# A change to a kernel

A Trainium2 kernel in raw Bass. Each change is traced through the code before it is run; then its result is given, and at the end why.

## The inputs

From the reference program:

~~~python
kernel_name = 'mk_prb_d1_jaxref_r4_01e920'
_drawn_inputs = setup_inputs
def setup_inputs(seed: int=0):
    np.random.seed(seed)
    _w = jnp.asarray
    def _L0_attn_setup():
        import jax, jax.numpy as jnp
        import numpy as np
        B, N, C = (2, 512, 256)
        H = 16
        D = C // H
        key = jax.random.key(seed)
        ks = jax.random.split(key, 5)
        s = 0.02
        return {'x': jax.random.normal(ks[0], (B, N, C), dtype=jnp.float32), 'qkv_w': jax.random.normal(ks[1], (C, 3 * C), dtype=jnp.float32) * s, 'qkv_b': jax.random.normal(ks[2], (3 * C,), dtype=jnp.float32) * s, 'proj_w': jax.random.normal(ks[3], (C, C), dtype=jnp.float32) * s, 'proj_b': jax.random.normal(ks[4], (C,), dtype=jnp.float32) * s}
    _L0_attn_in = _L0_attn_setup()
    def _L0_ffn_setup():
        import jax, jax.numpy as jnp
        import numpy as np
        DIM = 256
        HIDDEN = 768
        SCALE = 1.0 / 127.0
        def _dequant(w_int, dtype):
            return w_int.astype(dtype) * jnp.asarray(SCALE, dtype)
        key = jax.random.key(seed)
        k_x, k_g, k_u, k_d = jax.random.split(key, 4)
        x = jax.random.normal(k_x, (4, 512, DIM), dtype=jnp.float32)
        w_gate = jax.random.randint(k_g, (HIDDEN, DIM), -127, 128, dtype=jnp.int32)
        w_up = jax.random.randint(k_u, (HIDDEN, DIM), -127, 128, dtype=jnp.int32)
        w_down = jax.random.randint(k_d, (DIM, HIDDEN), -127, 128, dtype=jnp.int32)
        return {'x': x, 'w_gate': w_gate, 'w_up': w_up, 'w_down': w_down}
    _L0_ffn_in = _L0_ffn_setup()
    _d = {'L0_attn_x': _L0_attn_in['x'], 'L0_attn_qkv_w': _L0_attn_in['qkv_w'], 'L0_attn_qkv_b': _L0_attn_in['qkv_b'], 'L0_attn_proj_w': _L0_attn_in['proj_w'], 'L0_attn_proj_b': _L0_attn_in['proj_b'], 'L0_ffn_w_gate': _L0_ffn_in['w_gate'], 'L0_ffn_w_up': _L0_ffn_in['w_up'], 'L0_ffn_w_down': _L0_ffn_in['w_down']}
    _x0 = _d['L0_attn_x']
    _d['L0_attn_x'] = jax.random.normal(jax.random.fold_in(jax.random.key(seed), 1), (8, 512, 256), dtype=_x0.dtype)
    del _x0
    return _d
def setup_inputs(seed=0):
    import zlib
    import numpy as np
    out = dict(_drawn_inputs(seed))
    spreads = {}
    factors = {'L0_attn_qkv_w': 64.0,
     'L0_attn_qkv_b': 64.0,
     'L0_attn_proj_w': 64.0,
     'L0_attn_proj_b': 64.0}
    for name, (base, spread) in spreads.items():
        noise = np.random.default_rng([zlib.crc32(name.encode()), seed]).standard_normal(out[name].shape)
        drawn = base * np.exp(spread * noise) if base else spread * noise
        out[name] = jnp.asarray(drawn.astype(out[name].dtype))
    for name, factor in factors.items():
        out[name] = (out[name] * factor).astype(out[name].dtype)
    return out
~~~

## The kernel

This version passes the check below. Parts that the changes do not touch are left out, as marked.

~~~python
from contextlib import ExitStack
import concourse.bass as bass
from concourse import mybir
F32 = mybir.dt.float32
F32R = mybir.dt.float32r
I32 = mybir.dt.int32
ALU = mybir.AluOpType
ACT = mybir.ActivationFunctionType
AX_X = mybir.AxisListType.X
P = 128
ROWS = 8
TOK = 512
NT = TOK // P
C = 256
KC = C // P
HEADS = 16
HD = C // HEADS
HG = 4
NG = HEADS // HG
PAIRS = HEADS // 2
HID = 768
KH = HID // P
STEPS = NG * NT
LEAD = 6
SCALE = float(HD) ** -0.5
QUANT = 1.0 / 127.0
EPS = 1e-5
HALF = 64
STACK = 3 * HD
WITH_MAX = STACK + 2
DENSE_BANKS = 3
WARM_UP = 8
SPREADS = 2
STACK_LOADS = 8
MAX_DELAY = 1
HIGH_AT = (0, 1)
BUSY_AFTER = {"last": 4, ("o", 3): 4, ("ot", 1): 4}
STEADY = [
    (0, 2, "v", 0, 0),
    (1, 2, "v", 1, 0),
    (2, 0, "up", 4, 0), (2, 1, "max", 1, 0), (2, 2, "o", 3, -1), (2, 2, "gate", 5, 0),
    (3, 0, "ot", 1, -1), (3, 2, "up", 5, 0), (3, 2, "xn", 0, 1),
    (4, 0, "xn", 1, 1), (4, 2, "proj", 0, -1),
    (5, 0, "q", 0, 1), (5, 2, "proj", 1, -1),
    (6, 0, "k", 0, 1), (6, 1, "max", 2, 0), (6, 2, "q", 1, 1),
    (7, 0, "o", 0, 0), (7, 2, "k", 1, 1),
    (8, 2, "down", 0, 0),
    (9, 0, "o", 1, 0), (9, 2, "down", 1, 0),
    (10, 1, "max", 3, 0), (10, 2, "down", 2, 0),
    (11, 0, "gate", 0, 1), (11, 2, "down", 3, 0),
    (12, 0, "up", 0, 1), (12, 2, "gate", 1, 1),
    (13, 0, "up", 1, 1), (13, 2, "o", 2, 0), (13, 2, "gate", 2, 1),
    (14, 0, "up", 2, 1), (14, 1, "max", 0, 1), (14, 2, "gate", 3, 1),
    (15, 0, "up", 3, 1), (15, 2, "ot", 0, 0), (15, 2, "gate", 4, 1),
]
WPREP = ("wgate", "wup", "wdown")
FIRST = [
    (0, 0, "xn", 0, 1), (0, 0, "xn", 1, 1), (1, 0, "q", 0, 1), (1, 2, "k", 0, 1),
    (2, 0, "wgate", 0, 1), (2, 0, "wgate", 1, 1), (2, 0, "wgate", 2, 1),
    (3, 0, "wup", 0, 1), (3, 0, "wup", 1, 1), (3, 0, "wup", 2, 1),
    (4, 0, "wdown", 0, 1), (4, 0, "wdown", 1, 1), (4, 0, "wdown", 2, 1),
    (5, 0, "q", 1, 1), (6, 0, "k", 1, 1),
    (7, 0, "gate", 0, 1), (7, 2, "up", 0, 1),
    (10, 2, "gate", 1, 1), (11, 2, "up", 1, 1),
    (12, 2, "gate", 2, 1), (13, 2, "up", 2, 1), (13, 2, "max", 0, 1),
    (14, 2, "gate", 3, 1),
    (15, 0, "up", 3, 1), (15, 2, "gate", 4, 1),
]
ON_ACT = ("xn", "q", "k", "max", "ot", "gate") + WPREP
ALL = tuple({kind for _, _, kind, _, _ in STEADY + FIRST})
SQUARES_AFTER = ("gate", 1)
DECISION_AFTER = ("max", 0)
STATS_AT = ((8, 0), (8, 2), (9, 0), (9, 2))
AVERAGE_AT = (10, 0)
HIGH_DELAY = 2
SLOTS = 3
class Row:
    def __init__(self, at, like):
        self.at, self.like = at, like
    def has(self, offset):
        return 0 <= self.like + offset < ROWS
def chunks_of(like):
    if like < 0:
        return FIRST
    return [c for c in STEADY if 0 <= like + c[4] < ROWS]
def rows_of(engine, step):
    step(Row(-1, -1))
    step(Row(0, 0))
    with engine.Fori(1, ROWS - 2) as b:
        step(Row(b, 1))
    step(Row(ROWS - 2, ROWS - 2))
    step(Row(ROWS - 1, ROWS - 1))
    step(Row(ROWS, ROWS))
PER_ROW = {kind: sum(c[2] == kind for c in STEADY) for kind in ALL}
def count(row, kinds, chunk=None, kind=None, index=None):
    like = row.like
    mine = chunks_of(like)
    if chunk is None:
        (chunk,) = [c for c in mine if c[2] == kind and c[3] == index]
    total = sum(c[2] in kinds for r in range(-1, like) for c in chunks_of(r))
    total += sum(c[2] in kinds for c in mine[:mine.index(chunk) + 1])
    return total + sum(PER_ROW[kind] for kind in kinds) * (row.at - like)
OFFSET = {c[2:4]: c[4] for c in STEADY}
def of_data(row, offset, kind, index):
    back = offset - OFFSET[kind, index]
    return count(Row(row.at + back, row.like + back), ALL, kind=kind, index=index)
def build(nc, x, qkv_w, qkv_b, proj_w, proj_b, w_gate, w_up, w_down, out):
    x_rows = x.rearrange("b (t p) c -> b p t c", p=P)
    out_rows = out.rearrange("b (t p) c -> b p t c", p=P)
    q_spread = nc.dram_tensor("q_spread", [C, 2, TOK], F32, kind="Internal").ap()
    k_spread = nc.dram_tensor("k_spread", [C, 2, TOK], F32, kind="Internal").ap()
    with ExitStack() as ctx:
        def sb(name, shape, dt=F32):
            return ctx.enter_context(nc.sbuf_tensor(name, shape, dt))
        def ps(name, shape):
            return ctx.enter_context(nc.psum_tensor(name, shape, F32))
        def sem(name):
            return ctx.enter_context(nc.semaphore(name))
        w_qkv = [sb(f"w_qkv{i}", [P, KC, 3 * C], F32R) for i in "hl"]
        w_g = [sb(f"w_g{i}", [P, KC, HID], F32R) for i in "hl"]
        w_u = [sb(f"w_u{i}", [P, KC, HID], F32R) for i in "hl"]
        w_d = [sb(f"w_d{i}", [P, KH, C], F32R) for i in "hl"]
        w_p = [sb(f"w_p{i}", [P, KC, C], F32R) for i in "hl"]
# ... lines 124 to 127 left out
        xn = sb("xn", [P, NT, C])
# ... lines 129 to 133 left out
        xn_t = [sb(f"xn_t{i}", [P, KC, TOK], F32R) for i in "hl"]
        qk_parts = [sb(f"qk_parts{i}", [P, 2, 2, TOK], F32R) for i in range(KC)]
        ot_parts = sb("ot_parts", [P, KC, 2, TOK], F32R)
# ... lines 137 to 149 left out
        hid_t = [sb(f"hid_t{i}", [P, KH, TOK], F32R) for i in "hl"]
# ... lines 151 to 176 left out
        w_low = sem("w_low")
        w_float = sem("w_float")
        squares_done = sem("squares_done")
        squares_sum = sem("squares_sum")
        exact_known = sem("exact_known")
        st_done = sem("st_done")
        exp_done = sem("exp_done")
        s_done = sem("s_done")
        max_done = sem("max_done")
        pv_done = sem("pv_done")
        o_raw_done = sem("o_raw_done")
        inv_done = sem("inv_done")
        dense_done = sem("dense_done")
        act_done = sem("act_done")
        dense_free = sem("dense_free")
        hid_high = sem("hid_high")
        hid_low = sem("hid_low")
        stats_done = sem("stats_done")
        moments_done = sem("moments_done")
        var_done = sem("var_done")
        rstd_done = sem("rstd_done")
        xn_done = sem("xn_done")
        resid_ready = sem("resid_ready")
        block = ctx.enter_context(nc.Block())
        def bank_of(row, chunk):
            return dense[(count(Row(row.like, row.like), ALL, chunk) - 1) % DENSE_BANKS]
        def chunks_at(row, step, slot):
            return [c for c in chunks_of(row.like) if c[:2] == (step, slot)]
        def pair_ahead(row, step, half):
            s = step + LEAD
            if not 0 <= STEPS * row.like + s < STEPS * ROWS:
                return None
            n = 2 * (s % NT) + half
            return s % STEPS // NT, n // NT, n % NT, 2 * (STEPS * row.at + s) + half, s // STEPS
        def score_bank(row, half):
            return st_bank if row.like == -1 and half == 1 else s_bank
        def after_scores(row, step):
            return row.like == ROWS - 1 and step >= STEPS - LEAD
        def transposed_bank(row, step, half):
            return s_bank if after_scores(row, step) and half == 1 else st_bank
        def of_row(row, offset):
            return Row(row.at + offset, row.like + offset)
        def weight_place(kind, i):
            w = {"wgate": w_g, "wup": w_u, "wdown": w_d}[kind]
            if kind == "wdown":
                return w, (slice(None), slice(2 * i, 2 * i + 2), slice(None))
            return w, (slice(None), slice(None), slice(C * i, C * (i + 1)))
        @block.sync
        def _(sp):
            def load_x(at):
                sp.dma_start(xn[:, :, :], x_rows[at]).then_inc(x_in, 16)
            def raw_weight(n, dst, src):
                sp.dma_start(dst, src).then_inc(w_in[n], 16)
            def spread_heads(row, kind, i):
                to, which = (q_spread, 0) if kind == "q" else (k_spread, 1)
                sp.wait_ge(dense_free, count(row, ALL, kind=kind, index=i))
                sp.dma_start(to[P * i:P * (i + 1)], qk_parts[i][:, which, :, :].bitcast(F32)).then_inc(spread[i], 16)
            def heads_spread(row, i):
                sp.wait_ge(bias_in, 48)
                sp.wait_ge(spread[i], 16 * SPREADS * (row.at + 2))
# ... lines 237 to 249 left out
            def step(row):
                if row.like == -1:
                    for half in range(2):
                        tiles = slice(half * NT // 2, (half + 1) * NT // 2)
                        sp.dma_start(xn[:, tiles, :], x_rows[0, :, tiles]).then_inc(x0_in[half], 16)
                    raw_weight(0, raw_qkv, qkv_w.rearrange("(k p) n -> p k n", p=P))
                    sp.dma_start(qk_bias[:, :], qkv_b[0:2 * C].rearrange("(k p) -> p k", p=P),
                                 allow_slow_non_contiguous=True).then_inc(bias_in, 16)
                    raw_weight(2, raw_g.bitcast(I32).rearrange("p (k n) -> p k n", n=C),
                               w_gate.rearrange("(k p) n -> p k n", p=P))
# ... lines 260 to 266 left out
                if row.has(2):
                    sp.wait_ge(dense_done, count(row, ALL, kind="xn", index=1))
                    load_x(row.at + 2)
                if row.has(1):
                    spread_heads(row, "q", 0)
                if row.like == ROWS:
                    for half in range(2):
                        tiles = slice(half * NT // 2, (half + 1) * NT // 2)
                        sp.wait_ge(dense_free, count(row, ALL, kind="proj", index=half))
                        sp.dma_start(out_rows[row.at - 1, :, tiles], resid[:, tiles, :]).then_inc(out_done, 16)
                    sp.wait_ge(out_done, 16 * (row.at + 1))
                elif row.has(-1):
                    sp.wait_ge(dense_free, count(row, ALL, kind="proj", index=1))
                    sp.dma_start(out_rows[row.at - 1], resid[:, :, :]).then_inc(out_done, 16)
                if row.has(1):
# ... lines 282 to 297 left out
        def _(pool):
# ... lines 299 to 306 left out
            def deviation(number):
                pool.wait_ge(moments_done, NT * (number + 1))
                nc.gpsimd.tensor_tensor(rstd[:, :], moments[:, :, 1], eps[:, :], ALU.add).then_inc(var_done, 1)
                pool.wait_ge(var_done, number + 1)
                nc.gpsimd.tensor_tensor(rstd[:, :], rstd[:, :], minus_half[:, :], ALU.pow).then_inc(rstd_done, 1)
            def normalise(number):
                pool.wait_ge(const_pool, 1)
                pool.wait_ge(rstd_done, number + 1)
                for t in range(NT):
                    nc.gpsimd.tensor_scalar(xn[:, t, :], xn[:, t, :], moments[:, t, 0:1], rstd[:, t:t + 1],
                                            ALU.subtract, ALU.mult).then_inc(xn_done, 1)
            def hidden_low(row, chunk):
                n = count(row, ("up",), chunk)
                pool.wait_ge(dense_free, count(row, ALL, chunk))
                pool.wait_ge(hid_high, n)
                m = chunk[3]
                nc.gpsimd.tensor_tensor(hid_t[1][:, m, :], hid[:, m % 2, :], hid_t[0][:, m, :].bitcast(F32),
                                        ALU.subtract).then_inc(hid_low, 1)
            def step(row):
                if row.like == -1:
                    deviation(0)
                    pool.wait_ge(dense_done, count(row, ALL, kind="wup", index=2))
                    nc.gpsimd.memset(v_ones[:, :, :, :], 1.0).then_inc(v_ones_ready, 1)
                for s in range(STEPS):
# ... lines 331 to 345 left out
        def _(act):
            def split_high(n, dst, src):
                act.wait_ge(w_in[n], 16)
                nc.scalar.activation(dst, src, ACT.Copy).then_inc(w_high, 1)
            def exp(row, s, half):
                n = 2 * (STEPS * row.at + s) + half
                act.wait_ge(st_done, n + 1)
                if half == 0 and STEPS * row.like + s >= 2:
                    act.wait_ge(pv_done, STEPS * row.at + s - 1)
                if row.like == 0 and s < 2:
                    act.wait_ge(squares_done, 3)
                nc.scalar.activation(probs[:, s % 2, 2 * half:2 * half + 2, :], transposed_bank(row, s, half)[:, :, :],
                                     ACT.Exp, scale=SCALE).then_inc(exp_done, 1)
            def take(row, chunk):
                _, _, kind, i, offset = chunk
                bank = bank_of(row, chunk)
                act.wait_ge(dense_done, count(row, ALL, chunk))
                if kind == "xn":
                    nc.scalar.activation(xn_t[0][:, i, :], bank[:, :], ACT.Copy).then_inc(act_done, 1)
                elif kind in ("q", "k"):
                    which = 0 if kind == "q" else 1
# ... lines 367 to 370 left out
                    nc.scalar.activation(qk_parts[i][:, which, HIGH_AT[which], :], bank[:, :], ACT.Identity,
                                         bias=qk_bias[:, KC * which + i:KC * which + i + 1]).then_inc(act_done, 1)
                elif kind == "max":
                    if 4 * (row.like + offset) + i >= 1:
                        act.wait_ge(max_in[(i - 1) % NG], 32 * (row.at + (1 if i else 0) + offset))
                    nc.scalar.activation(max_t[0][:, :], bank[0:HG * NT, 0:P], ACT.Copy).then_inc(act_done, 1)
                elif kind == "ot":
                    nc.scalar.activation(ot_parts[:, i, 0, :], bank[:, :], ACT.Copy).then_inc(act_done, 1)
                elif kind == "gate":
                    if count(Row(row.like, row.like), ("gate",), chunk) > 2:
                        two_before = (offset, "up", i - 2) if i >= 2 else (offset - 1, "up", i + KH - 2)
                        act.wait_ge(dense_free, of_data(row, *two_before))
                    nc.scalar.activation(gated[:, i % 2, :], bank[:, :], ACT.Tanh, scale=0.5 * QUANT).then_inc(act_done, 1)
                else:
# ... lines 385 to 387 left out
            def square_lows():
                act.wait_ge(dense_free, count(Row(-1, -1), ALL, kind="wdown", index=2))
                act.wait_ge(w_low, 3)
                for n, w in enumerate((w_g, w_u, w_d)):
                    if n:
                        act.wait_ge(squares_done, n)
                    low = w[1][:, :, :].rearrange("p k n -> p (k n)").bitcast(F32)
                    nc.scalar.activation(raw[:, 0:KH * C], low, ACT.Square,
                                         accum_out=low_squares[:, n:n + 1]).then_inc(squares_done, 1)
            def hidden_high(row, chunk):
                act.wait_ge(dense_free, count(row, ALL, chunk))
                m = chunk[3]
                nc.scalar.activation(hid_t[0][:, m, :], hid[:, m % 2, :], ACT.Copy).then_inc(hid_high, 1)
            def hidden_highs(row, at):
                for r in (of_row(row, -1), row):
                    if -1 <= r.like <= ROWS:
                        before = SLOTS * STEPS * (row.like - r.like) + at - HIGH_DELAY
                        for chunk in chunks_of(r.like):
                            if chunk[2] == "up" and SLOTS * chunk[0] + chunk[1] == before:
                                hidden_high(r, chunk)
            def maxima_taken(row, s, slot):
                if slot == 0:
                    s, slot = s - 1, SLOTS
                return [c for c in chunks_at(row, s, slot - MAX_DELAY) if c[2] == "max"]
            def load_max(row, chunk):
                g = chunk[3]
                act.wait_ge(dense_free, count(row, ALL, chunk))
                for part in range(2):
                    at = STACK + part
                    nc.scalar.dma_start(q_stack[at:at + HALF + 1:HALF, 2 * g:2 * g + 2].bitcast(F32),
                                        max_t[part][:, :].bitcast(F32)).then_inc(max_in[g], 16)
# ... lines 419 to 446 left out
        def _(dve):
            def statistics(t):
                nc.vector.bn_stats(stats[:, t, :], xn[:, t, :]).then_inc(stats_done, 1)
            def statistics_done(number):
                dve.wait_ge(stats_done, NT * (number + 1))
            def normalise_first():
                dve.wait_ge(rstd_done, 1)
                for t in range(NT):
                    nc.vector.tensor_scalar(xn[:, t, :], xn[:, t, :], moments[:, t, 0:1], rstd[:, t:t + 1],
                                            ALU.subtract, ALU.mult).then_inc(xn_done, 1)
            def average():
                for t in range(NT):
                    nc.vector.bn_aggr(moments[:, t, :], stats[:, t, :]).then_inc(moments_done, 1)
            def maxima(row, s, half):
                g, pair, qt, n, ahead = pair_ahead(row, s, half)
                dve.wait_ge(s_done, n + 1)
                nc.vector.tensor_reduce(neg_max[:, g % 2, :, NT * pair + qt], score_bank(row, half)[:, :, :], AX_X,
                                        ALU.max, negate=True).then_inc(max_done, 1)
            def take(row, chunk):
                _, _, kind, i, offset = chunk
                bank = bank_of(row, chunk)
                if kind in ON_ACT:
                    dve.wait_ge(act_done, count(row, ON_ACT, chunk))
                else:
                    dve.wait_ge(dense_done, count(row, ALL, chunk))
                if kind == "xn":
                    nc.vector.tensor_tensor(xn_t[1][:, i, :], bank[:, :], xn_t[0][:, i, :].bitcast(F32),
                                            ALU.subtract).then_inc(dense_free, 1)
                elif kind in ("q", "k"):
                    which = 0 if kind == "q" else 1
                    high = HIGH_AT[which]
                    nc.vector.scalar_tensor_tensor(qk_parts[i][:, which, 1 - high, :], bank[:, :],
                                                   qk_bias[:, KC * which + i:KC * which + i + 1],
                                                   qk_parts[i][:, which, high, :].bitcast(F32),
                                                   ALU.add, ALU.subtract).then_inc(dense_free, 1)
                elif kind == "v":
                    if i == 0 and row.has(-1):
# ... lines 484 to 487 left out
                    for u in range(2):
                        done = nc.vector.tensor_tensor(v_ones[:, 2 * i + u, :, 0:HD],
                                                       bank[:, C * u:C * (u + 1)].rearrange("p (h d) -> p h d", d=HD),
                                                       v_bias[:, :].rearrange("p (h d) -> p h d", d=HD), ALU.add)
                    done.then_inc(dense_free, 1)
                elif kind == "max":
                    nc.vector.tensor_tensor(max_t[1][:, :], bank[0:HG * NT, 0:P], max_t[0][:, :].bitcast(F32),
                                            ALU.subtract).then_inc(dense_free, 1)
                elif kind == "o":
                    heads = bank[:, :].rearrange("p (t h d) -> p t h d", t=NT, h=HG)
                    if 4 * (row.like + offset) + i >= 1:
                        dve.wait_ge(dense_free, count(row, ALL, chunk) - 1)
                    nc.vector.reciprocal(inv_sum[:, :, :], heads[:, :, :, HD]).then_inc(inv_done, 1)
                    dve.wait_ge(inv_done, 4 * (row.at + offset) + i + 1)
                    nc.vector.tensor_tensor(
                        o_norm[:, :, HG * HD * i:HG * HD * (i + 1)].rearrange("p t (h d) -> p t h d", d=HD),
                        heads[:, :, :, 0:HD], inv_sum[:, :, :].unsqueeze(3).broadcast_to([P, NT, HG, HD]),
                        ALU.mult).then_inc(dense_free, 1)
                elif kind == "ot":
                    nc.vector.tensor_tensor(ot_parts[:, i, 1, :], bank[:, :], ot_parts[:, i, 0, :].bitcast(F32),
                                            ALU.subtract).then_inc(dense_free, 1)
                elif kind == "gate":
                    nc.vector.scalar_tensor_tensor(gated[:, i % 2, :], gated[:, i % 2, :], 1.0, bank[:, :], ALU.add,
                                                   ALU.mult).then_inc(dense_free, 1)
                elif kind == "up":
                    n = count(row, ("up",), chunk)
                    if count(Row(row.like, row.like), ("up",), chunk) > 2:
                        dve.wait_ge(hid_high, n - 2)
                        dve.wait_ge(hid_low, n - 2)
                    dve.wait_ge(dense_free, of_data(row, offset, "gate", i))
                    nc.vector.scalar_tensor_tensor(hid[:, i % 2, :], bank[:, :], 0.5 * QUANT ** 3, gated[:, i % 2, :],
                                                   ALU.mult, ALU.mult).then_inc(dense_free, 1)
                elif kind == "down":
                    if i == 0:
                        dve.wait_ge(resid_ready, NT * (row.at + 1))
                    nc.vector.tensor_tensor(resid[:, i, :], bank[:, 0:C], resid[:, i, :],
                                            ALU.add).then_inc(dense_free, 1)
                elif kind == "proj":
                    if i == 0:
                        dve.wait_ge(dense_free, count(of_row(row, -1), ALL, kind="down", index=3))
                    both = resid[:, 2 * i:2 * i + 2, :]
                    nc.vector.tensor_tensor(both, bank[:, :].rearrange("p (t n) -> p t n", t=2), both,
                                            ALU.add).then_inc(dense_free, 1)
                else:
                    w, cols = weight_place(kind, i)
                    nc.vector.tensor_tensor(w[1][cols],
                                            bank[:, :].rearrange("p (a n) -> p a n", a=2),
                                            w[0][cols].bitcast(F32), ALU.subtract).then_inc(dense_free, 1)
            def split_low(n, dst, src, high):
                dve.wait_ge(w_high, n)
                nc.vector.tensor_tensor(dst, src, high.bitcast(F32), ALU.subtract).then_inc(w_low, 1)
            def to_float(n, ints):
                dve.wait_ge(w_in[n], 16)
                nc.vector.tensor_copy(ints, ints.bitcast(I32)).then_inc(w_float, 1)
# ... lines 542 to 554 left out
            def decide():
                dve.wait_ge(squares_sum, 1)
                nc.vector.tensor_scalar(all_exact[:, :], o_bank[0:1, 0:1], 0.0, None,
                                        ALU.is_equal).then_inc(exact_known, 1)
# ... lines 559 to 586 left out
        def _(pe):
            SPLIT = ((0, 0), (1, 0), (0, 1))
            STATIONARY_EXACT = ((0, 0), (0, 1))
            MOVING_EXACT = ((0, 0), (1, 0))
            def scores_t(row, s, half):
# ... lines 592 to 598 left out
                elif after_scores(row, s) and half == 1:
                    pe.wait_ge(max_done, 2 * STEPS * ROWS)
                elif STEPS * row.like + s > 0 or half > 0:
                    pe.wait_ge(exp_done, n)
                else:
                    pe.wait_ge(max_done, 2 * LEAD)
                for r in range(2):
                    rows = slice(HALF * r, HALF * r + WITH_MAX)
                    done = nc.tensor.matmul(transposed_bank(row, s, half)[:, r, :],
                                            k_stack[rows, pair, P * kt:P * (kt + 1)], q_stack[rows, pair, :],
                                            start=True, stop=True, tile_position=(HALF * r, 0))
                done.then_inc(st_done, 1)
            def scores(row, s, half):
                g, p, qt, n, ahead = pair_ahead(row, s, half)
                pair = 2 * g + p
                if p == 0 and qt == 0:
                    pe.wait_ge(stack_in[g], 16 * STACK_LOADS * (row.at + ahead + 1))
                if row.like >= 0:
                    pe.wait_ge(max_done, n)
                elif STEPS * row.like + s + LEAD > 0:
                    pe.wait_ge(max_done, n - 1)
                for r in range(2):
                    rows = slice(HALF * r, HALF * r + STACK)
                    done = nc.tensor.matmul(score_bank(row, half)[:, r, :], q_stack[rows, pair, P * qt:P * (qt + 1)],
                                            k_stack[rows, pair, :], start=True, stop=True, tile_position=(HALF * r, 0))
                done.then_inc(s_done, 1)
            def probs_v(row, s):
                g, kt = (s - 1) % STEPS // NT, (s - 1) % NT
                n = STEPS * row.at + s
                pe.wait_ge(exp_done, 2 * n)
                if s == 1 or s == 1 + NT // 2:
                    pe.wait_ge(dense_free, count(row, ALL, kind="v", index=s // 2))
                if kt == 0 and STEPS * row.like + s > 1:
                    pe.wait_ge(o_raw_done, NG * row.at + s // NT)
                for j in range(HG):
                    done = nc.tensor.matmul(o_bank[32 * j:32 * (j + 1), :], v_ones[:, kt, HG * g + j, :],
                                            probs[:, (s - 1) % 2, j, :], start=kt == 0, stop=kt == NT - 1,
                                            tile_position=(0, 32 * j))
                done.then_inc(pv_done, 1)
            def product(bank, stationary, moving, tiles, parts=SPLIT, moving_low=None):
                for n, (a, b) in enumerate(parts):
                    if b == 1 and moving_low is not None:
                        pe.wait_ge(dense_free, moving_low)
                    for k in range(tiles):
                        done = nc.tensor.matmul(bank, stationary(a, k), moving(b, k), start=n == 0 and k == 0,
                                                stop=n == len(parts) - 1 and k == tiles - 1)
                return done
            def chunk_products(row, chunk, exact):
                _, _, kind, i, offset = chunk
                bank = bank_of(row, chunk)
                n = count(row, ALL, chunk)
                if count(Row(row.like, row.like), ALL, chunk) > DENSE_BANKS:
                    pe.wait_ge(dense_free, n - DENSE_BANKS)
                if kind == "xn":
                    if i == 0:
                        pe.wait_ge(xn_done, NT * (row.at + 2))
                    for t in range(NT):
                        done = nc.tensor.transpose(bank[:, P * t:P * (t + 1)], xn[:, t, P * i:P * (i + 1)], ident[:, :])
                elif kind in ("q", "k"):
                    if kind == "q" and i == 0:
                        pe.wait_ge(act_done, count(row, ON_ACT, kind="xn", index=1))
                    if i == 0 and row.like == -1:
                        pe.wait_ge(w_low, 1 if kind == "q" else 2)
                    base = (0 if kind == "q" else C) + P * i
                    low = count(row, ALL, kind="xn", index=1) if kind == "q" and i == 0 else None
                    done = product(bank[:, :], lambda a, k: w_qkv[a][:, k, base:base + P],
                                   lambda b, k: xn_t[b][:, k, :], KC, moving_low=low)
                elif kind == "v":
                    for u in range(2):
                        t = 2 * i + u
                        done = product(bank[:, C * u:C * (u + 1)], lambda a, k: xn_t[a][:, k, P * t:P * (t + 1)],
                                       lambda b, k: w_qkv[b][:, k, 2 * C:3 * C], KC)
                elif kind == "max":
                    pe.wait_ge(max_done, 2 * NT * (NG * (row.at + offset) + i + 1))
                    done = nc.tensor.transpose(bank[0:HG * NT, 0:P],
                                               neg_max[:, i % 2, :, :].rearrange("p r n -> p (r n)"), ident[:, :])
                elif kind == "o":
                    pe.wait_ge(o_raw_done, NG * (row.at + offset) + i + 1)
                    for t in range(NT):
                        done = nc.tensor.transpose(bank[:, P * t:P * (t + 1)], o_raw[:, P * t:P * (t + 1)], ident[:, :])
                elif kind == "ot":
                    pe.wait_ge(dense_free, of_data(row, offset, "o", 2 * i + 1))
                    for t in range(NT):
                        done = nc.tensor.transpose(bank[:, P * t:P * (t + 1)], o_norm[:, t, P * i:P * (i + 1)],
                                                   ident[:, :])
                elif kind in ("gate", "up"):
                    w = w_g if kind == "gate" else w_u
                    if kind == "gate" and count(Row(row.like, row.like), ("gate",), chunk) == 1:
                        pe.wait_ge(dense_free, count(Row(-1, -1), ALL, kind="wup", index=2))
                    done = product(bank[:, :], lambda a, k: w[a][:, k, P * i:P * (i + 1)],
                                   lambda b, k: xn_t[b][:, k, :], KC, STATIONARY_EXACT if exact else SPLIT)
                elif kind == "down":
                    if i == 0:
                        pe.wait_ge(hid_high, KH * (row.at + 1))
                        pe.wait_ge(hid_low, KH * (row.at + 1))
                    done = product(bank[:, 0:C], lambda a, k: hid_t[a][:, k, P * i:P * (i + 1)],
                                   lambda b, k: w_d[b][:, k, :], KH, MOVING_EXACT if exact else SPLIT)
                elif kind == "proj":
                    if i == 0:
                        pe.wait_ge(dense_free, count(row, ALL, kind="ot", index=1))
                    for u in range(2):
                        t = 2 * i + u
                        done = product(bank[:, C * u:C * (u + 1)], lambda a, k: ot_parts[:, k, a, P * t:P * (t + 1)],
                                       lambda b, k: w_p[b][:, k, :], KC)
                elif kind == "wdown":
                    pe.wait_ge(w_float, 3)
                    d = raw_d.rearrange("p (k n) -> p k n", n=HID)
                    for t in range(4):
                        m, c = 2 * i + t // 2, t % 2
                        done = nc.tensor.transpose(bank[:, P * t:P * (t + 1)], d[:, c, P * m:P * (m + 1)], ident[:, :])
                else:
                    pe.wait_ge(w_float, 1 if kind == "wgate" else 2)
                    w = (raw_g if kind == "wgate" else raw_u).rearrange("p (k n) -> p k n", n=C)
                    for t in range(4):
                        c, m = t // 2, 2 * i + t % 2
                        done = nc.tensor.transpose(bank[:, P * t:P * (t + 1)], w[:, m, P * c:P * (c + 1)], ident[:, :])
                done.then_inc(dense_done, 1)
            def sum_squares():
                pe.wait_ge(squares_done, 3)
                for n in range(3):
                    done = nc.tensor.matmul(o_bank[0:1, 0:1], minus_half[:, 0:1], low_squares[:, n:n + 1],
                                            start=n == 0, stop=n == 2)
                done.then_inc(squares_sum, 1)
            def stay_busy(turns):
                for _ in range(turns):
                    nc.tensor.transpose(st_bank[:, 0, 0:P], ident[:, :], ident[:, :])
            def chunks(row, s, slot, exact):
                for chunk in chunks_at(row, s, slot):
                    chunk_products(row, chunk, exact)
                    if row.like == ROWS:
                        stay_busy(BUSY_AFTER.get(chunk[2:4], 0))
                    if row.like == -1 and chunk[2:4] == ("xn", 1):
                        stay_busy(8)
                    if row.like == -1 and chunk[2:4] == DECISION_AFTER:
                        sum_squares()
            def pairs(row, s, half):
                if row.has(0):
                    scores_t(row, s, half)
                if pair_ahead(row, s, half):
                    scores(row, s, half)
            def step(row, exact):
                for s in range(STEPS):
                    chunks(row, s, 0, exact)
                    pairs(row, s, 0)
                    if 0 < STEPS * row.like + s <= STEPS * ROWS:
                        probs_v(row, s)
                        if row.like == ROWS:
                            stay_busy(BUSY_AFTER["last"])
                    chunks(row, s, 1, exact)
                    pairs(row, s, 1)
                    chunks(row, s, 2, exact)
            def rows_from_0(exact):
                step(Row(0, 0), exact)
                with pe.Fori(1, ROWS - 2) as b:
                    step(Row(b, 1), exact)
                step(Row(ROWS - 2, ROWS - 2), exact)
                step(Row(ROWS - 1, ROWS - 1), exact)
                step(Row(ROWS, ROWS), exact)
# ... lines 757 to 767 left out
_INS = ["L0_attn_x", "L0_attn_qkv_w", "L0_attn_qkv_b", "L0_attn_proj_w", "L0_attn_proj_b",
        "L0_ffn_w_gate", "L0_ffn_w_up", "L0_ffn_w_down"]
def kernel(**inputs):
# ... lines 771 to 776 left out
    for name in _INS:
        a = _np.ascontiguousarray(inputs[name])
        arrays[f"in_{name}"] = a
        args.append(nc.dram_tensor(f"in_{name}", a.shape, _mybir.dt.from_np(a.dtype), kind="ExternalInput").ap())
    out = nc.dram_tensor("out_0", (ROWS, TOK, C), F32, kind="ExternalOutput").ap()
# ... lines 782 to 785 left out
~~~

## The check

Each version is built for the chip and then run in the instruction-level simulator with its race detector on. The run must end, and the outputs must be finite and agree with the reference within bounds. A version can fail by a data race, a semaphore race, a deadlock, NaN or inf, wrong values, a read of memory that it has not written, or a refusal by the build. The simulator fills memory that was never written with NaN and refuses most reads of bytes that still belong to an earlier tile. The race detector takes semaphore waits and drains, with what follows from them, as order. Queue order serves between TensorE's matmuls and transposes, except in the row-tile case below; on another engine it does not order a compute instruction's write after an earlier compute instruction's read, whatever the distance. It also counts as data races, when nothing orders them, two engines on one PSUM bank and 32-partition quadrant, reads included; two matmuls from different row tiles of one tiling mode into one bank and quadrant; and two Pool instructions in which different Q7 cores both read or both write the same 16 partitions, the cores being counted from each operand's start partition. A wait on an engine's compute instruction covers its earlier compute instructions. Most reads of SBUF or PSUM bytes last written under another tensor's name are refused, padding included.

## Change 1, to the kernel above

~~~diff
--- before.py
+++ after.py
@@ -36,23 +36,44 @@
 HIGH_AT = (0, 1)
 BUSY_AFTER = {"last": 4, ("o", 3): 4, ("ot", 1): 4}
 STEADY = [
-    (0, 2, "v", 0, 0),
-    (1, 2, "v", 1, 0),
-    (2, 0, "up", 4, 0), (2, 1, "max", 1, 0), (2, 2, "o", 3, -1), (2, 2, "gate", 5, 0),
-    (3, 0, "ot", 1, -1), (3, 2, "up", 5, 0), (3, 2, "xn", 0, 1),
-    (4, 0, "xn", 1, 1), (4, 2, "proj", 0, -1),
-    (5, 0, "q", 0, 1), (5, 2, "proj", 1, -1),
-    (6, 0, "k", 0, 1), (6, 1, "max", 2, 0), (6, 2, "q", 1, 1),
-    (7, 0, "o", 0, 0), (7, 2, "k", 1, 1),
-    (8, 2, "down", 0, 0),
-    (9, 0, "o", 1, 0), (9, 2, "down", 1, 0),
-    (10, 1, "max", 3, 0), (10, 2, "down", 2, 0),
-    (11, 0, "gate", 0, 1), (11, 2, "down", 3, 0),
-    (12, 0, "up", 0, 1), (12, 2, "gate", 1, 1),
-    (13, 0, "up", 1, 1), (13, 2, "o", 2, 0), (13, 2, "gate", 2, 1),
-    (14, 0, "up", 2, 1), (14, 1, "max", 0, 1), (14, 2, "gate", 3, 1),
-    (15, 0, "up", 3, 1), (15, 2, "ot", 0, 0), (15, 2, "gate", 4, 1),
+    (0, 2, "v", 0, 0), (1, 0, "v", 1, 0),
+    (1, 1, "o", 3, -1), (1, 2, "gate", 4, 0), (2, 0, "up", 4, 0),
+    (2, 1, "max", 1, 0), (2, 2, "ot", 1, -1), (2, 2, "gate", 5, 0), (3, 0, "up", 5, 0),
+    (3, 1, "xn", 0, 1), (3, 2, "xn", 1, 1),
+    (4, 2, "proj", 0, -1), (5, 0, "proj", 1, -1),
+    (5, 1, "o", 0, 0), (5, 2, "q", 0, 1), (6, 0, "k", 0, 1),
+    (6, 1, "max", 2, 0), (6, 2, "q", 1, 1), (7, 0, "k", 1, 1),
+    (8, 2, "down", 0, 0), (9, 0, "down", 1, 0),
+    (9, 1, "o", 1, 0), (10, 1, "max", 3, 0),
+    (10, 2, "down", 2, 0), (11, 0, "down", 3, 0),
+    (11, 2, "gate", 0, 1), (12, 0, "up", 0, 1),
+    (12, 2, "gate", 1, 1), (13, 0, "up", 1, 1),
+    (13, 1, "o", 2, 0), (13, 2, "gate", 2, 1), (14, 0, "up", 2, 1),
+    (14, 1, "max", 0, 1), (14, 2, "gate", 3, 1), (15, 0, "up", 3, 1),
+    (15, 2, "ot", 0, 0),
 ]
+WORK = [
+    (0, 2, "v", 0, 1, 0),
+    (1, 1, "o", 3, None, 0), (1, 2, "gate", 4, None, 0),
+    (2, 1, "max", 1, None, 0), (2, 1, "ot", 1, None, 0), (2, 2, "gate", 5, None, 0),
+    (3, 1, "xn", 0, None, 0), (3, 1, "xn", 1, None, 0), (3, 2, "proj", 0, 0, 0),
+    (4, 2, "proj", 0, 1, 0),
+    (5, 1, "o", 0, None, 0), (5, 2, "q", 0, None, 0),
+    (6, 1, "max", 2, None, 0), (6, 2, "q", 1, None, 0),
+    (7, 2, "down", 0, 0, 0),
+    (8, 2, "down", 0, 1, 0),
+    (9, 1, "o", 1, None, 0), (9, 2, "down", 2, 0, 0),
+    (10, 1, "max", 3, None, 0), (10, 2, "down", 2, 1, 0),
+    (11, 2, "gate", 0, None, 0),
+    (12, 2, "gate", 1, None, 0),
+    (13, 1, "o", 2, None, 0), (13, 2, "gate", 2, None, 0),
+    (14, 1, "max", 0, None, 0), (14, 2, "gate", 3, None, 0),
+    (15, 1, "ot", 0, None, 0), (15, 2, "v", 0, 0, 1),
+]
+TOGETHER = {
+    ("v", 0): ("v", 1), ("q", 0): ("k", 0), ("q", 1): ("k", 1), ("proj", 0): ("proj", 1),
+    ("down", 0): ("down", 1), ("down", 2): ("down", 3), **{("gate", i): ("up", i) for i in range(KH)},
+}
 WPREP = ("wgate", "wup", "wdown")
 FIRST = [
     (0, 0, "xn", 0, 1), (0, 0, "xn", 1, 1), (1, 0, "q", 0, 1), (1, 2, "k", 0, 1),
@@ -61,11 +82,12 @@
     (4, 0, "wdown", 0, 1), (4, 0, "wdown", 1, 1), (4, 0, "wdown", 2, 1),
     (5, 0, "q", 1, 1), (6, 0, "k", 1, 1),
     (7, 0, "gate", 0, 1), (7, 2, "up", 0, 1),
-    (10, 2, "gate", 1, 1), (11, 2, "up", 1, 1),
-    (12, 2, "gate", 2, 1), (13, 2, "up", 2, 1), (13, 2, "max", 0, 1),
-    (14, 2, "gate", 3, 1),
-    (15, 0, "up", 3, 1), (15, 2, "gate", 4, 1),
+    (10, 2, "gate", 1, 1), (11, 0, "up", 1, 1),
+    (12, 2, "gate", 2, 1), (13, 0, "up", 2, 1), (13, 2, "max", 0, 1),
+    (14, 2, "gate", 3, 1), (15, 0, "up", 3, 1),
 ]
+FIRST_WORK = [(s, slot, kind, i, None, 0) for s, slot, kind, i, _ in FIRST if kind not in ("k", "up")]
+FIRST_WORK.append((15, 2, "v", 0, 0, 1))
 ON_ACT = ("xn", "q", "k", "max", "ot", "gate") + WPREP
 ALL = tuple({kind for _, _, kind, _, _ in STEADY + FIRST})
 SQUARES_AFTER = ("gate", 1)
@@ -202,6 +224,8 @@
             return dense[(count(Row(row.like, row.like), ALL, chunk) - 1) % DENSE_BANKS]
         def chunks_at(row, step, slot):
             return [c for c in chunks_of(row.like) if c[:2] == (step, slot)]
+        def named(row, kind, i):
+            return [c for c in chunks_of(row.like) if c[2:4] == (kind, i)]
         def pair_ahead(row, step, half):
             s = step + LEAD
             if not 0 <= STEPS * row.like + s < STEPS * ROWS:
@@ -635,39 +659,85 @@
                                             probs[:, (s - 1) % 2, j, :], start=kt == 0, stop=kt == NT - 1,
                                             tile_position=(0, 32 * j))
                 done.then_inc(pv_done, 1)
-            def product(bank, stationary, moving, tiles, parts=SPLIT, moving_low=None):
-                for n, (a, b) in enumerate(parts):
-                    if b == 1 and moving_low is not None:
-                        pe.wait_ge(dense_free, moving_low)
-                    for k in range(tiles):
-                        done = nc.tensor.matmul(bank, stationary(a, k), moving(b, k), start=n == 0 and k == 0,
-                                                stop=n == len(parts) - 1 and k == tiles - 1)
+            def product(terms, half, low=None):
+                if half is not None:
+                    middle = len(terms) // 2
+                    terms = terms[:middle] if half == 0 else terms[middle:]
+                waited = False
+                for term in terms:
+                    (stationary, moving, bank), first, last, moves_low = term
+                    if low is not None and moves_low and not waited:
+                        pe.wait_ge(dense_free, low)
+                        waited = True
+                    for turn in range(2):
+                        for r in range(2):
+                            c = (r + turn) % 2
+                            rows = slice(HALF * r, HALF * (r + 1))
+                            done = nc.tensor.matmul(bank[c], stationary[c][rows], moving[c][rows],
+                                                    start=first and turn == 0, stop=last and turn == 1,
+                                                    tile_position=(HALF * r, 0))
                 return done
-            def chunk_products(row, chunk, exact):
-                _, _, kind, i, offset = chunk
+            def terms_of(banks, stationary, moving, tiles, parts=SPLIT):
+                return [(([stationary(c, a, k) for c in range(2)], [moving(c, b, k) for c in range(2)], banks),
+                         n == 0 and k == 0, n == len(parts) - 1 and k == tiles - 1, b == 1)
+                        for n, (a, b) in enumerate(parts) for k in range(tiles)]
+            def bank_free(row, chunk):
+                if count(Row(row.like, row.like), ALL, chunk) > DENSE_BANKS:
+                    pe.wait_ge(dense_free, count(row, ALL, chunk) - DENSE_BANKS)
+            def two_chunks(row, kind, i, half, exact):
+                (one,), (two,) = named(row, kind, i), named(row, *TOGETHER[kind, i])
+                banks = [bank_of(row, c) for c in (one, two)]
+                if half != 1:
+                    bank_free(row, two)
+                whole = [b[:, :] for b in banks]
+                low = None
+                if kind == "q":
+                    if i == 0:
+                        pe.wait_ge(act_done, count(row, ON_ACT, kind="xn", index=1))
+                        low = count(row, ALL, kind="xn", index=1)
+                    if i == 0 and row.like == -1:
+                        pe.wait_ge(w_low, 2)
+                    terms = terms_of(whole, lambda c, a, k: w_qkv[a][:, k, C * c + P * i:C * c + P * (i + 1)],
+                                     lambda c, b, k: xn_t[b][:, k, :], KC)
+                elif kind == "v":
+                    terms = []
+                    for u in range(2):
+                        terms += terms_of([b[:, C * u:C * (u + 1)] for b in banks],
+                                          lambda c, a, k: xn_t[a][:, k, P * (2 * c + u):P * (2 * c + u + 1)],
+                                          lambda c, b, k: w_qkv[b][:, k, 2 * C:3 * C], KC)
+                elif kind == "gate":
+                    if row.like == -1 and i == 0:
+                        pe.wait_ge(dense_free, count(row, ALL, kind="wup", index=2))
+                    terms = terms_of(whole, lambda c, a, k: (w_g, w_u)[c][a][:, k, P * i:P * (i + 1)],
+                                     lambda c, b, k: xn_t[b][:, k, :], KC, STATIONARY_EXACT if exact else SPLIT)
+                elif kind == "down":
+                    if i == 0 and half == 0:
+                        pe.wait_ge(hid_high, KH * (row.at + 1))
+                        pe.wait_ge(hid_low, KH * (row.at + 1))
+                    terms = terms_of([b[:, 0:C] for b in banks],
+                                     lambda c, a, k: hid_t[a][:, k, P * (i + c):P * (i + c + 1)],
+                                     lambda c, b, k: w_d[b][:, k, :], KH, MOVING_EXACT if exact else SPLIT)
+                else:
+                    if half == 0:
+                        pe.wait_ge(dense_free, count(row, ALL, kind="ot", index=1))
+                    terms = []
+                    for u in range(2):
+                        terms += terms_of([b[:, C * u:C * (u + 1)] for b in banks],
+                                          lambda c, a, k: ot_parts[:, k, a, P * (2 * c + u):P * (2 * c + u + 1)],
+                                          lambda c, b, k: w_p[b][:, k, :], KC)
+                done = product(terms, half, low)
+                if half != 0:
+                    done.then_inc(dense_done, 2)
+            def transposes(row, kind, i):
+                (chunk,) = named(row, kind, i)
+                offset = chunk[4]
                 bank = bank_of(row, chunk)
-                n = count(row, ALL, chunk)
-                if count(Row(row.like, row.like), ALL, chunk) > DENSE_BANKS:
-                    pe.wait_ge(dense_free, n - DENSE_BANKS)
+                bank_free(row, chunk)
                 if kind == "xn":
                     if i == 0:
                         pe.wait_ge(xn_done, NT * (row.at + 2))
                     for t in range(NT):
                         done = nc.tensor.transpose(bank[:, P * t:P * (t + 1)], xn[:, t, P * i:P * (i + 1)], ident[:, :])
-                elif kind in ("q", "k"):
-                    if kind == "q" and i == 0:
-                        pe.wait_ge(act_done, count(row, ON_ACT, kind="xn", index=1))
-                    if i == 0 and row.like == -1:
-                        pe.wait_ge(w_low, 1 if kind == "q" else 2)
-                    base = (0 if kind == "q" else C) + P * i
-                    low = count(row, ALL, kind="xn", index=1) if kind == "q" and i == 0 else None
-                    done = product(bank[:, :], lambda a, k: w_qkv[a][:, k, base:base + P],
-                                   lambda b, k: xn_t[b][:, k, :], KC, moving_low=low)
-                elif kind == "v":
-                    for u in range(2):
-                        t = 2 * i + u
-                        done = product(bank[:, C * u:C * (u + 1)], lambda a, k: xn_t[a][:, k, P * t:P * (t + 1)],
-                                       lambda b, k: w_qkv[b][:, k, 2 * C:3 * C], KC)
                 elif kind == "max":
                     pe.wait_ge(max_done, 2 * NT * (NG * (row.at + offset) + i + 1))
                     done = nc.tensor.transpose(bank[0:HG * NT, 0:P],
@@ -681,25 +751,6 @@
                     for t in range(NT):
                         done = nc.tensor.transpose(bank[:, P * t:P * (t + 1)], o_norm[:, t, P * i:P * (i + 1)],
                                                    ident[:, :])
-                elif kind in ("gate", "up"):
-                    w = w_g if kind == "gate" else w_u
-                    if kind == "gate" and count(Row(row.like, row.like), ("gate",), chunk) == 1:
-                        pe.wait_ge(dense_free, count(Row(-1, -1), ALL, kind="wup", index=2))
-                    done = product(bank[:, :], lambda a, k: w[a][:, k, P * i:P * (i + 1)],
-                                   lambda b, k: xn_t[b][:, k, :], KC, STATIONARY_EXACT if exact else SPLIT)
-                elif kind == "down":
-                    if i == 0:
-                        pe.wait_ge(hid_high, KH * (row.at + 1))
-                        pe.wait_ge(hid_low, KH * (row.at + 1))
-                    done = product(bank[:, 0:C], lambda a, k: hid_t[a][:, k, P * i:P * (i + 1)],
-                                   lambda b, k: w_d[b][:, k, :], KH, MOVING_EXACT if exact else SPLIT)
-                elif kind == "proj":
-                    if i == 0:
-                        pe.wait_ge(dense_free, count(row, ALL, kind="ot", index=1))
-                    for u in range(2):
-                        t = 2 * i + u
-                        done = product(bank[:, C * u:C * (u + 1)], lambda a, k: ot_parts[:, k, a, P * t:P * (t + 1)],
-                                       lambda b, k: w_p[b][:, k, :], KC)
                 elif kind == "wdown":
                     pe.wait_ge(w_float, 3)
                     d = raw_d.rearrange("p (k n) -> p k n", n=HID)
@@ -723,13 +774,19 @@
                 for _ in range(turns):
                     nc.tensor.transpose(st_bank[:, 0, 0:P], ident[:, :], ident[:, :])
             def chunks(row, s, slot, exact):
-                for chunk in chunks_at(row, s, slot):
-                    chunk_products(row, chunk, exact)
+                for step_at, slot_at, kind, i, half, ahead in (FIRST_WORK if row.like == -1 else WORK):
+                    table = of_row(row, ahead)
+                    if (step_at, slot_at) != (s, slot) or table.like > ROWS or not named(table, kind, i):
+                        continue
+                    if (kind, i) in TOGETHER:
+                        two_chunks(table, kind, i, half, exact)
+                    else:
+                        transposes(table, kind, i)
                     if row.like == ROWS:
-                        stay_busy(BUSY_AFTER.get(chunk[2:4], 0))
-                    if row.like == -1 and chunk[2:4] == ("xn", 1):
+                        stay_busy(BUSY_AFTER.get((kind, i), 0))
+                    if row.like == -1 and (kind, i) == ("xn", 1):
                         stay_busy(8)
-                    if row.like == -1 and chunk[2:4] == DECISION_AFTER:
+                    if row.like == -1 and (kind, i) == DECISION_AFTER:
                         sum_squares()
             def pairs(row, s, half):
                 if row.has(0):
~~~

### Trace

1. The hunks, in order.
   - `STEADY` is reordered. New `WORK` lists PE issue slots with a half and a row-ahead field, and `TOGETHER` pairs chunks.
   - `FIRST` loses `gate 4` and moves some `up` entries. `FIRST_WORK` drops `k` and `up` and appends `("v", 0, 0, 1)`.
   - `named` looks chunks up by kind and index.
   - `product` now takes terms and issues 64-row matmuls into two dense banks with `tile_position=(HALF * r, 0)`. `terms_of`, `bank_free` and `two_chunks` are new. `dense_done` rises by 2 per pair.
   - `chunk_products` becomes `transposes`; its matmul branches are gone.
   - `chunks` walks `WORK`/`FIRST_WORK`.

2. Table order against counts. `STEADY` holds v 2, o 4, max 4, gate 6, up 6, ot 2, xn 2, proj 2, q 2, k 2, down 4, which is 36 per row. 36 mod 3 is 0, so `bank_of` computed from `row.like` still gives the right bank inside `Fori`.
   PE issue order in a middle row is v0+v1, o3, gate4+up4, max1, ot1, gate5+up5, xn0, xn1, proj0+1, o0, q0+k0, max2, q1+k1, down0+1, o1, (half of down2+3), max3, (rest), gate0+up0, and so on to ot0. That matches `STEADY`, except that down2's first half is issued before max3.

3. Does that exception break `dense_done`? If max3 has count n, down2 is n+1 and down3 is n+2. Half 0 runs `bank_free(row, two)`, a wait for `dense_free` at n-1, which is o1's evacuation; o1 has already been issued, so the wait can end. Half 0 increments nothing. max3 raises `dense_done` to n, and half 1 then raises it by 2. The three counts occupy three different banks, so the open down groups are not cleared by max3's transpose. The order holds.

4. The ahead entry: at (15, 2) of a row, `("v", 0, 0, 1)` works on the next row's table. If ot0 of this row has count N, v0 and v1 are N+1 and N+2. `bank_free` waits for N-1, the `up 3` chunk. o3 next has N+3 and waits for N. In row 7 the table has like 8, and `named` finds no `v` there because offset 0 gives 8, outside `ROWS`. In row -1, the ahead `v` follows the `max 0` entry at (13, 2), whose `sum_squares` waits for `squares_done` 3. ACT's `square_lows` waited for `w_low` 3 before those increments, so the printed chain orders PE after three `w_low` increments. What the third one covers lies in left-out lines (prepare). No deadlock shows.

5. The removed waits. `q` with i = 0 formerly waited for `w_low` 1 and `k` for 2; the pair now waits for 2. `gate` 0 keeps its wait on `wup` 2. `down` and `proj` keep theirs, on half 0 only, and half 1 comes later on the same queue. `low` is waited for once, before the first term that reads `xn_t[1]`. Closed.

6. Operands of the new matmuls. `stationary[c][rows]` takes 64 partitions, 0-63 or 64-127, of a [128, 128] slice, and `moving[c][rows]` the same partitions. Row positions 0 and 64 match their start partitions, as the Trainium skill's TensorE page demands of a tile position. Outputs start at partition 0 and span 128, with at most 512 fp32 columns: one bank each. No refusal shows here.

7. Which banks does each matmul of one term write? The lines are:
   `for turn in range(2):` / `for r in range(2):` / `c = (r + turn) % 2` / `matmul(bank[c], stationary[c][rows], moving[c][rows], ...)`.
   - turn 0, r 0: c 0, row tile 0, `bank[0]`, start on the first term.
   - turn 0, r 1: c 1, row tile 64, `bank[1]`, start on the first term.
   - turn 1, r 0: c 1, row tile 0, `bank[1]`, accumulates.
   - turn 1, r 1: c 0, row tile 64, `bank[0]`, accumulates.
   Within a turn the two row tiles hit different banks, so the interleave does avoid a collision between those neighbours.

8. Is anything ordering the second with the third? Both write `bank[1]`, all four quadrants, same columns, from row tile 64 and then row tile 0 of the same 64-row mode. No `wait_ge` stands between them; the only `then_inc` sits on the last matmul of the whole product. The tiles read different partition halves, so nothing in the array holds one for the other. The stated check lets queue order serve between TensorE instructions except across row tiles of one tiling mode in one bank and quadrant. The Trainium skill's PSUM page says likewise that different row tiles cannot access one bank at the same time, that software must synchronise them, and that doing so raises a collision, or silently wrong sums at one or two columns. The same clash joins the first and fourth matmuls on `bank[0]`.

9. Could in-order matmul completion rescue this? The TensorE page reports matmul starts and ends monotone in program order, yet row tiles starting about 4 ns apart; ordered ends do not stop two streams overlapping in one bank. The streams of the second and third matmuls can overlap. It is also an accumulation: the third matmul must add onto what the second wrote into `bank[1]`. The suspicion stands.

10. Does every instance meet it? First trip: row -1, q0+k0 at (1, 0): `KC` = 2 tiles, 3 parts, 6 terms, 24 matmuls into two banks, each bank written by both row tiles. A middle trip, gate and up 0 at (11, 2), has 6 terms under `SPLIT` or 4 with `exact`. The last, proj half 1 in row `ROWS`, has 6 terms. All repeat the pattern, and across terms too: the fourth matmul, row tile 64 on `bank[0]`, precedes the next term's first, row tile 0 on `bank[0]`.

11. Other places that use row tiles. `scores_t` writes `[:, r, :]` and `scores` writes `score_bank(row, half)[:, r, :]`, so r selects separate output planes there; their bank shapes are left out. `probs_v` splits columns, with disjoint partitions, which is another rule. Neither offers an ordering between the matmuls of one `product` call.

12. Evacuation. ACT and DVE wait for `dense_done`, raised by the last matmul of the pair, whose wait covers earlier PE work. Readers therefore come after both banks are finished. This closes.

13. Weighing. Slot order, counts, halves and operand shapes trace cleanly. The cross-row-tile writes into a shared bank are unordered on every schedule and first arise at q0+k0 in the prologue, well before any value could be compared. The forecast is a PSUM data race reported by the detector.

Verdict before the run: it fails with a data race (chance of passing: 4 in 100).

### Result

The version failed with a data race.

~~~text
PsumBankConflict: PSUM bank conflict (core 0): PE WRITE(dense0) and the earlier PE WRITE(dense0) both use PSUM bank 5, partitions 0-31, and nothing orders them: the earlier instruction is PE instruction #50 and engine PE is only synchronized with PE instructions through #40. PSUM collision: two Tensor Engine matmuls from different row tiles (stationary operands at SBUF partitions 64 and 0, tiling mode 64x128) write the same PSUM bank quadrant (partitions 0-127 and 0-127) without ordering. The PE array runs different row tiles of one tiling mode concurrently; on trn2 this is NRT error 1004 (PSUM_COLLISION) at 4 or more fp32 columns per matmul and silently wrong sums at 1-2 columns.
Prior Instruction I-2479 :  PE Matmult out=[dt.float32@dense0_set:[[512, 128], [1, 512]]] in=[dt.float32r@xn_th_set+65536:[[1024, 64], [1, 512]], dt.float32r@w_qkvh_set+98560:[[1536, 64], [1, 128]]] start_tensor_calc=True stop_tensor_calc=False tile_size=(64, 128) tile_position=(64, 0) 
Current Instruction I-2480 :  PE Matmult out=[dt.float32@dense0_set:[[512, 128], [1, 512]]] in=[dt.float32r@xn_th_set:[[1024, 64], [1, 512]], dt.float32r@w_qkvh_set+256:[[1536, 64], [1, 128]]] start_tensor_calc=False stop_tensor_calc=False tile_size=(64, 128) tile_position=(0, 0) 
~~~

## Trying a fix

Step 8 of the trace found it. Message: PE #50 (I-2479) wrote `dense0` (bank 5) at tile position 64 in turn 0; I-2480 adds there at position 0 in turn 1, and PE is synchronised only through #40. Each change of row tile within one tiling mode on one bank and quadrant needs a completed wait or an explicit drain.

~~~diff
--- before.py
+++ after.py
@@ -219,4 +219,5 @@
         rstd_done = sem("rstd_done")
         xn_done = sem("xn_done")
+        turned = sem("turned")
         resid_ready = sem("resid_ready")
         block = ctx.enter_context(nc.Block())
@@ -660,20 +661,31 @@
                                             tile_position=(0, 32 * j))
                 done.then_inc(pv_done, 1)
-            def product(terms, half, low=None):
+            def pair_work(like):
+                return [w for w in (FIRST_WORK if like == -1 else WORK)
+                        if w[2:4] in TOGETHER and named(Row(like + w[5], like + w[5]), *w[2:4])]
+            def turn_number(row, work):
+                total = sum(len(pair_work(r)) for r in range(-1, row.like))
+                total += pair_work(row.like).index(work) + 1
+                return total + sum(w[2:4] in TOGETHER for w in WORK) * (row.at - row.like)
+            def product(terms, half, low, number):
                 if half is not None:
                     middle = len(terms) // 2
                     terms = terms[:middle] if half == 0 else terms[middle:]
                 waited = False
-                for term in terms:
-                    (stationary, moving, bank), first, last, moves_low = term
-                    if low is not None and moves_low and not waited:
-                        pe.wait_ge(dense_free, low)
-                        waited = True
-                    for turn in range(2):
+                turns = (1, 0) if half == 1 else (0, 1)
+                for turn in turns:
+                    if turn != turns[0]:
+                        done.then_inc(turned, 1)
+                        pe.wait_ge(turned, number)
+                    for term in terms:
+                        (stationary, moving, bank), first, last, moves_low = term
+                        if low is not None and moves_low and not waited:
+                            pe.wait_ge(dense_free, low)
+                            waited = True
                         for r in range(2):
                             c = (r + turn) % 2
                             rows = slice(HALF * r, HALF * (r + 1))
                             done = nc.tensor.matmul(bank[c], stationary[c][rows], moving[c][rows],
-                                                    start=first and turn == 0, stop=last and turn == 1,
+                                                    start=first and turn == turns[0], stop=last and turn == turns[1],
                                                     tile_position=(HALF * r, 0))
                 return done
@@ -685,5 +697,5 @@
                 if count(Row(row.like, row.like), ALL, chunk) > DENSE_BANKS:
                     pe.wait_ge(dense_free, count(row, ALL, chunk) - DENSE_BANKS)
-            def two_chunks(row, kind, i, half, exact):
+            def two_chunks(row, kind, i, half, exact, number):
                 (one,), (two,) = named(row, kind, i), named(row, *TOGETHER[kind, i])
                 banks = [bank_of(row, c) for c in (one, two)]
@@ -726,5 +738,5 @@
                                           lambda c, a, k: ot_parts[:, k, a, P * (2 * c + u):P * (2 * c + u + 1)],
                                           lambda c, b, k: w_p[b][:, k, :], KC)
-                done = product(terms, half, low)
+                done = product(terms, half, low, number)
                 if half != 0:
                     done.then_inc(dense_done, 2)
@@ -775,10 +787,11 @@
                     nc.tensor.transpose(st_bank[:, 0, 0:P], ident[:, :], ident[:, :])
             def chunks(row, s, slot, exact):
-                for step_at, slot_at, kind, i, half, ahead in (FIRST_WORK if row.like == -1 else WORK):
+                for work in (FIRST_WORK if row.like == -1 else WORK):
+                    step_at, slot_at, kind, i, half, ahead = work
                     table = of_row(row, ahead)
                     if (step_at, slot_at) != (s, slot) or table.like > ROWS or not named(table, kind, i):
                         continue
                     if (kind, i) in TOGETHER:
-                        two_chunks(table, kind, i, half, exact)
+                        two_chunks(table, kind, i, half, exact, turn_number(row, work))
                     else:
                         transposes(table, kind, i)
~~~

All terms of one turn run before one completed wait swaps the row tiles. Half 1 starts with the assignment that half 0 ended with, so no unwaited swap remains; bank reuse is ordered by `dense_free`. `v` and `proj` halves are whole groups. The new count is 7 calls in row -1 and 16 per middle row; it must agree with loop execution. Reordered evacuations or left-out waits may hide a second fault, which is the larger risk. Chance of passing: 77 in 100.

The patched version passed the check.

The pass confirms that a completed wait at each swap of row tiles closes the race; it was not run on a chip. The patch cures the fault and keeps the pairing of chunks. It gives up the overlap across the swap inside each `product` call: turn 1 of a call starts only after its turn 0 has ended (the reverse in half 1). Its boundary between halves has no wait, since each bank keeps its row tile there. No other printed place needs mending.

## Why change 1 failed

Two matmuls from different row tiles of one tiling mode may not write one PSUM bank and quadrant unless a completed wait or an explicit drain orders them; queue order does not serve there. The rule is in the check and in the Trainium skill's PSUM page, which agree.

Before the change, `product` gave each matmul all 128 rows, so the dense banks met no change of row tile and queue order was enough. A chip would be harmed too; not run there.

The trace in hindsight. The forecast was right, and step 8 decided it. Step 10 placed the first case at q0+k0, as the message does. The recounts hold: 36 chunks per row, 6 terms and 24 matmuls for q0+k0, 6 terms in proj half 1. The result settles step 9's doubt for the check: queue order did not serve. The pass of the patched version bears out steps 2 to 4, on counts, banks and the absence of a deadlock, for the check. The PSUM planes of `scores` in step 11 rest on left-out bank shapes, and the third `w_low` increment in step 4 on left-out lines.

To carry over. When matmuls of one tiling mode run on several row tiles, list for each PSUM bank and quadrant which row tiles write it, and require a completed semaphore wait or a drain between the two wherever the row tile of that bank and quadrant changes, even when neighbours within one turn use different banks.
